# A change to a kernel

A Trainium2 kernel in raw Bass. Each change is traced through the code before it is run; then its result is given, and at the end why.

## The inputs

From the reference program:

~~~python
kernel_name = 'mk_decoder_preln_d1_seqx_r8_f31f26'
~~~

The reference program's inputs, by name, type and shape:

~~~text
x: float32 [16, 128, 128]
ctx_512: float32 [16, 128, 64]
L0_attn_A_log: float32 [128, 16]
L0_attn_D_param: float32 [128]
L0_attn_Wd: float32 [128, 128]
L0_attn_bd: float32 [128]
L0_attn_WB: float32 [128, 16]
L0_attn_bB: float32 [16]
L0_attn_WC: float32 [128, 16]
L0_attn_bC: float32 [16]
L0_attn_Wr: float32 [128, 4]
L0_attn_br: float32 [4]
L0_attn_up_w: float32 [4, 128, 512]
L0_attn_up_b: float32 [4, 512]
L0_attn_down_w: float32 [4, 512, 128]
L0_attn_down_b: float32 [4, 128]
L0_attn_ln_w: float32 [128]
L0_attn_ln_b: float32 [128]
L0_xattn_Wq: float32 [128, 128]
L0_xattn_bq: float32 [128]
L0_xattn_Wk: float32 [64, 128]
L0_xattn_bk: float32 [128]
L0_xattn_Wv: float32 [64, 128]
L0_xattn_bv: float32 [128]
L0_ffn_wg: float32 [128, 8]
L0_ffn_fc1_w: float32 [8, 512, 128]
L0_ffn_fc1_b: float32 [8, 512]
L0_ffn_fc2_w: float32 [8, 512, 128]
L0_ffn_fc2_b: float32 [8, 128]
L0_ffn_ln_gamma: float32 [128]
L0_ffn_ln_beta: float32 [128]
~~~

## The kernel

This version passes the check below. Parts that the changes do not touch are left out, as marked.

~~~python
from contextlib import ExitStack
import concourse.bass as bass
from concourse import mybir
ALU = mybir.AluOpType
ACT = mybir.ActivationFunctionType
AX = mybir.AxisListType
F32 = mybir.dt.float32
BF16 = mybir.dt.bfloat16
U32 = mybir.dt.uint32
I32 = mybir.dt.int32
P = 128
TILES = 16
GT = 4
PG = TILES // GT
GW = GT * P
SIZES = (4, 4, 4, 4)
G = len(SIZES)
START = [sum(SIZES[:g]) for g in range(G)]
TOKENS = TILES * P
NS = 16
UNITS = G * NS
CTXD = 64
E1 = 4
E2 = 8
FT = 4
HID = FT * P
NROW = 2 * NS + 1
CAP = 2 * int(1.25 * ((TOKENS + E2 - 1) // E2))
CT = CAP // P
SLOTS = E2 * CAP
LATE = SIZES[-1] * P
EARLY = CAP - LATE
EARLY_TOKENS = TOKENS - LATE
LT = LATE // P
# ... lines 35 to 37 left out
ROW = P + 1
# ... lines 39 to 42 left out
CLIP_H = 100.0
LOW = -3.0e38
# ... lines 45 to 55 stand in the diff
def mix_at(k, step):
    g, r = divmod(k - NS - 1 - step, NS)
    return g if r == 0 and 0 <= g < G else None
KV_SLOTS = [[NS * (g + 1) + r for r in (11, 12, 14)] for g in range(G - 2)]
KV_SLOTS += [[NS * (G - 1) + r for r in (3, 5, 6)], [NS * (G - 1) + r for r in (10, 14, 15)]]
def kv_at(k, step):
    at_step = [slots[step] for slots in KV_SLOTS]
    return at_step.index(k) if k in at_step else None
LATE_STEPS = {0: 0, 1: 0, 2: 1, 3: 1, 4: 2, 5: 3, 6: 4, 7: 5, 9: 6, 10: 6, 11: 7, 12: 8, 13: 9, 14: 10, 15: 11,
              16: 12, 17: 13, 18: 13, 19: 14, 20: 15, 21: 16, 22: 17}
LATE_PLACES = 20
def att_at(k, step):
    for g in range(G):
# ... lines 69 to 75 stand in the diff
    return range(0, START[2]) if g == 1 else tiles_of(g)
# ... lines 77 to 83 stand in the diff
    return G - 2 if k == FIRSTS_SLOT else next(
        (g for g in range(1, G) if g != G - 2 and att_at(k, 21) == g), None)
def firsts_at(k):
    found = []
    for g in range(1, G):
        first = next(s for s in range(NS * (G + 3)) if places_at(s) == g)
        for n, i in enumerate(counted(g)):
            if k == first + (n // 2 if g < G - 1 else 0):
# ... lines 92 to 100 stand in the diff
    with ExitStack() as st:
        def sb(name, shape, dt=F32):
            return st.enter_context(nc.sbuf_tensor(name, shape, dt))
        def sem(name):
            return st.enter_context(nc.semaphore(name))
# ... lines 106 to 111 left out
        yD = sb("yD", [P, TOKENS])
        acc = sb("acc", [P, TILES, P])
# ... lines 114 to 122 left out
        am = sb("am", [P, GT, P])
        a = sb("a", [P, A_RING, GT, P])
# ... lines 125 to 136 stand in the diff
        fc1raw = hid2[:].rearrange("p a b c -> p (a b c)")[:, 0:E2 * HID].rearrange(
# ... lines 138 to 143 stand in the diff
        yslot = sb("yslot", [P, 2, GW])
        first_y = yD[:, :].rearrange("p (i d) -> p i d", d=P)
        second_y = xT[:, :].rearrange("p (i d) -> p i d", d=P)
        blank = yslot[:].rearrange("p b n -> p (b n)")[:, 0:GT * ROW].rearrange("p (j n) -> p j n", n=ROW)
# ... lines 148 to 150 left out
        slot_no = sb("slot_no", [P, LT])
# ... lines 152 to 170 left out
        ident = sb("ident", [P, P])
        ident_bf = sb("ident_bf", [P, P], BF16)
        tri = sb("tri", [P, P], BF16)
        ones_bf = sb("ones_bf", [P, P], BF16)
        selid = sb("selid", [3 * NROW, NROW], BF16)
        iota8 = sb("iota8", [P, 8])
        nhalf = sb("nhalf", [P, TILES])
        vecs = sb("vecs", [NVEC, P])
        cols = sb("cols", [P, NVEC])
# ... lines 180 to 186 left out
        wv_sb = sb("wv_sb", [CTXD, P])
        wg_sb = sb("wg_sb", [P, E2])
# ... lines 189 to 195 stand in the diff
        vpe = sb("vpe", [P, TILES])
        nmr = sb("nmr", [P, TILES])
# ... lines 198 to 204 left out
        ix = sb("ix", [P, 2, TILES, 8], U32)
        ixf = sb("ixf", [P, 2, TILES, 8])
        dif = sb("dif", [P, 2, TILES, 10])
# ... lines 208 to 214 stand in the diff
        oh_bf = sb("oh_bf", [P, 2, TILES, 8], BF16)
        off = sb("off", [P, TILES + 1, 2, 8])
# ... lines 217 to 224 left out
        bank = [st.enter_context(nc.psum_tensor(f"bank{i}", [P, GW], F32)) for i in range(8)]
        C_BANK, MIX_BANK, DOWN_BANK, ATT_BANK = 1, 2, 5, 7
        PRE_BANK = MIX_BANK
        B_BANKS = (0, 3)
        UP_BANKS = (4, 6)
# ... lines 230 to 232 left out
        ld_moe1, ld_fc, ld_fb, ld_affine = sem("ld_moe1"), sem("ld_fc"), sem("ld_fb"), sem("ld_affine")
        dve_done = sem("dve_done")
# ... lines 235 to 251 left out
        a_done, B_ps, C_ps, y_started, summed = sem("a_done"), sem("B_ps"), sem("C_ps"), sem("y_started"), sem("summed")
        fcT_ps, fcT_done = sem("fcT_ps"), sem("fcT_done")
        ctxT_ps, ctxT_done = sem("ctxT_ps"), sem("ctxT_done")
# ... lines 255 to 261 stand in the diff
        zeroed, scattered = sem("zeroed"), sem("scattered")
# ... lines 263 to 267 left out
        y_sent = [sem(f"y_sent{k}") for k in range(2)]
# ... lines 269 to 275 stand in the diff
            return t[:, p * GW:(p + 1) * GW]
        def quads(p):
            return slice(p * GT, (p + 1) * GT)
        def width(g):
            return SIZES[g] * P
        def grp(t, g):
            return t[:, START[g] * P:START[g] * P + width(g)]
        def gsl(g):
            return slice(START[g], START[g] + SIZES[g])
# ... lines 285 to 298 left out
        def tiles3(t):
            return t.rearrange("p (j n) -> p j n", n=P)
        @block.vector
        def _(v):
            n = [0]
            def do(ins):
                ins.then_inc(dve_done, 1)
                n[0] += 1
                return n[0]
            def link(ins):
                v.wait_ge(dve_done, do(ins))
# ... lines 310 to 444 left out
            def one_hot(dst, sl, k, r):
                shape = [P, sl.stop - sl.start, 8]
                return v.tensor_tensor(dst, ixf[:, k, sl, r:r + 1].to_broadcast(shape),
                                       iota8[:].unsqueeze(1).to_broadcast(shape), ALU.is_equal)
            def route_first(g):
                v.wait_ge(lg_ps[0], g + 1)
                v.wait_ge(ld_w2, 16 * N_W2)
# ... lines 452 to 456 left out
            def inverse_sum(g, k):
                sl = csl(g) if k else gsl(g)
                v.wait_ge(ex_done[k], g if k else g + 1)
# ... lines 460 to 480 stand in the diff
                at["nmx", g] = n[0]
            def add_attention(g):
                v.wait_ge(p_done, g + 1)
                link(v.reciprocal(rps[:, gsl(g)], psums[:, gsl(g)]))
# ... lines 485 to 500 left out
            def choices(g):
                sl = csl(g)
                v.wait_ge(dve_done, at["ixf", 1, g])
# ... lines 504 to 519 left out
            def places(g):
# ... lines 521 to 523 left out
                cum = bank[count_bank(g)][:, 0:2 * ng * 8].rearrange("p (r i e) -> p r i e", r=2, i=ng)
                tot = bank[count_bank(g)][:, 2 * ng * 8:4 * ng * 8].rearrange("p (r i e) -> p r i e", r=2, i=ng)
# ... lines 526 to 585 left out
            def late_spots(g):
                sl = gsl(g)
                v.wait_ge(dve_done, n[0])
                for r, base in enumerate((from_low, from_top)):
                    do(v.tensor_tensor(ahead[:, sl, :] if r else loc[:, 0, sl, :], oh[:, r, sl, :],
                                       base[:].unsqueeze(1).to_broadcast([P, SIZES[g], 8]), ALU.mult))
                v.wait_ge(dve_done, n[0])
                for r, src in enumerate((loc[:, 0, sl, :], ahead[:, sl, :])):
# ... lines 594 to 602 stand in the diff
                if k == PRE0 + 1:
# ... lines 604 to 613 left out
                if (g := pre_at(k, 14)) is not None:
# ... lines 615 to 624 stand in the diff
                if (g := att_at(k, 3)) is not None:
                    ln_stats(x_tok, gsl(g), g, 2)
# ... lines 627 to 652 left out
                around(k)
# ... lines 654 to 659 stand in the diff
            drive(0)
# ... lines 661 to 703 left out
            def take_out(t):
                e, j = t // LT, t % LT
                v.wait_ge(dn2_ps, t + 1)
                if j == 0:
                    v.wait_ge(y_sent[e % 2], 16 * GT * (e // 2 + 1))
                do(v.tensor_tensor(yslot[:, e % 2, j * P:(j + 1) * P], bank[4 + t % 2][:, 0:P],
                                   fb_b[:, e, :], ALU.add))
                at["yslot", t] = n[0]
# ... lines 712 to 756 left out
        def _(sp):
            def load(dst, src, done):
                sp.dma_start(dst, src).then_inc(done, 16)
# ... lines 760 to 762 left out
            for dst, src in ((wd_sb[:], Wd), (Alog_sb[:], A_log), (wbc_sb[:, 0:NS], WB), (wbc_sb[:, NS:2 * NS], WC),
                             (bbc_b[:, 0:NS], everywhere(bB, NS)), (bbc_b[:, NS:2 * NS], everywhere(bC, NS))):
                load(dst, src, ld_w)
            for p in range(1, PG):
                load(x_tok[:, quads(p), :], x[quads(p)].rearrange("b t d -> t b d"), ld_x[p])
# ... lines 768 to 775 stand in the diff
            load(br_b[:], everywhere(br, E1), ld_w2)
            load(wq_sb[:], Wq, ld_w2)
            load(wk_sb[:], Wk, ld_w2)
            load(wv_sb[:], Wv, ld_w2)
            load(wg_sb[:], wg, ld_w2)
            load(ctx_tok[:], ctx.rearrange("b t d -> t b d"), ld_ctx)
            load(fc2[:], fc2_w.rearrange("e (t p) d -> p e t d", p=P), ld_fc)
            for q in range(QN):
# ... lines 784 to 794 stand in the diff
                    sp.wait_ge(dve_done, at["dest", e - 2])
                low = LATE0 + e * LATE
                sp.dma_start(xe_tok[:, e % 2, :, :], slots_in[low:low + LATE, :].rearrange(
                    "(j p) d -> p j d", p=P)).then_inc(ld_xe[e % 2], 16)
            for k in range(2):
                sp.wait_ge(y_sent[k], 16 * GT * (QN // 2))
# ... lines 801 to 804 left out
            for q in range(PG):
                sp.wait_ge(dve_done, at["out", q])
                sp.dma_start(out[quads(q)].rearrange("b t d -> t b d"), acc[:, quads(q), :]).then_inc(stored, 16)
            sp.wait_ge(stored, 16 * PG)
        @block.gpsimd
        def _(pool):
# ... lines 811 to 851 left out
            def inverse_root(sl, g, k):
# ... lines 853 to 861 left out
                pool.tensor_tensor(nmr[:, sl], nmr[:, sl], rstd[:, sl], ALU.mult).then_inc(rstd_done[k], 1)
# ... lines 863 to 877 left out
            def dispatch(r, i):
# ... lines 879 to 884 stand in the diff
                    pool.wait_ge(y_started, pre_of(g) + 1)
                else:
                    pool.wait_ge(summed, k)
                pool.wait_ge(dve_done, at["hc", k])
                pool.tensor_tensor(grp(yD, g), grp(yD, g), read_of(k), ALU.add).then_inc(summed, 1)
# ... lines 890 to 895 stand in the diff
                    inverse_root(slice(GT, TILES), 1, 0)
                if (g := pre_at(k, 5)) is not None and g:
                    split_rows(g)
                if (g := pre_at(k, 13)) is not None:
                    pool.wait_ge(normed[0], g + 1)
                    pool.wait_ge(ld_affine, 16 * N_AFFINE)
                    add_bias(quads(g), 1)
                if (g := pre_at(k, 7)) is not None:
                    pool.wait_ge(sp_ln, g + 1)
                    pool.wait_ge(relu_done, g + 1)
                    pool.tensor_tensor(quad(delta, g), quad(delta, g), z1[:], ALU.add).then_inc(delta_done, 1)
                if (g := pre_at(k, 8)) is not None:
                    pool.wait_ge(delta_done, g + 1)
                    pool.wait_ge(xT_done[0], g + 1)
                    pool.tensor_tensor(quad(u, g), quad(delta, g), quad(xT, g), ALU.mult).then_inc(u_done, 1)
                if (g := pre_at(k, 11)) is not None:
                    pool.wait_ge(dve_done, at["boundmax", g])
                    pool.wait_ge(absx_done, g + 1)
                    pool.tensor_tensor(z2[:], z2[:], absx[:], ALU.mult).then_inc(w_done, 1)
# ... lines 915 to 945 left out
            def send(half, j, to):
                pool.indirect_dma_start(y_rows[:], bass.IndirectOffsetOnAxis(ap=to, axis=0),
                                        yslot[:, half, j * P:(j + 1) * P], None, bounds_check=2 * TOKENS - 1,
                                        oob_is_err=False).then_inc(y_sent[half], 16)
# ... lines 950 to 963 left out
        def _(act):
            def load(dst, src, done):
                act.dma_start(dst, src).then_inc(done, 16)
# ... lines 967 to 970 left out
            act.wait_ge(ld_w, 16 * N_W)
            act.activation(Alog_sb[:], Alog_sb[:], ACT.Exp).then_inc(A_exp, 1)
            act.wait_ge(cols_ps, 1)
            act.activation(cols[:], bank[ATT_BANK][:, 0:NVEC], ACT.Copy).then_inc(cols_done, 1)
            act.wait_ge(cols_done, 1)
            act.wait_ge(const_done, N_CONST)
            def turn(k, g, dst, b):
                act.wait_ge(xT_ps[k], g + 1)
                act.activation(dst, bank[b][:, 0:dst.shape[-1]], ACT.Copy).then_inc(xT_done[k], 1)
# ... lines 980 to 993 left out
            def exp_scores(g, k):
# ... lines 995 to 1008 stand in the diff
                if (g := att_at(k, 1)) is not None:
                    normalize(1, g, gsl(g), acc, acc)
# ... lines 1011 to 1025 left out
                if (g := att_at(k, 10)) is not None:
                    act.wait_ge(dve_done, at["nmx", g])
                    for j, i in enumerate(tiles_of(g)):
                        act.activation(xn[:, i, :], bank[ATT_BANK][:, j * P:(j + 1) * P], ACT.Exp,
                                       bias=nmx[:, i:i + 1], accum_out=psums[:, i:i + 1]
                                       ).then_inc(p_done if j == SIZES[g] - 1 else p_step, 1)
# ... lines 1032 to 1037 left out
                if (g := pre_at(k, 4)) is not None:
# ... lines 1039 to 1041 left out
                    act.activation(z1[:], z0[:], ACT.Ln, bias=1.0).then_inc(sp_ln, 1)
# ... lines 1043 to 1048 left out
                if (g := pre_at(k, 3)) is not None:
# ... lines 1050 to 1052 left out
                    act.activation(z0[:], bank[MIX_BANK][:], ACT.Abs,
                                   bias=cols[:, C_BD:C_BD + 1]).then_inc(sp_exp, 1)
                    act.activation(quad(delta, g), bank[MIX_BANK][:], ACT.Relu,
                                   bias=cols[:, C_BD:C_BD + 1]).then_inc(relu_done, 1)
                if (g := pre_at(k, 7)) is not None:
                    act.wait_ge(rows_ps, g + 1)
                    if g >= 2:
                        act.wait_ge(summed, NS * (g - 1))
                    act.activation(rows[:, g % 2, :], bank[PRE_BANK][0:3 * NROW, 0:GW // 2].bitcast(BF16),
                                   ACT.Copy).then_inc(rows_done, 1)
                if (g := pre_at(k, 6)) is not None:
                    act.wait_ge(sp_ln, g + 1)
                    act.activation(absx[:], quad(xT, g), ACT.Abs).then_inc(absx_done, 1)
# ... lines 1066 to 1077 stand in the diff
                if (g := kv_at(k, 1)) is not None:
                    act.wait_ge(k_ps, g + 1)
                    if g == G - 1:
                        act.wait_ge(dve_done, at["bound", PG - 1])
                    act.activation(keys(g), bank[MIX_BANK][:, 0:width(g)], ACT.Identity,
                                   bias=cols[:, C_BK:C_BK + 1]).then_inc(k_done, 1)
                if (g := kv_at(k, 2)) is not None:
                    act.wait_ge(v_ps, g + 1)
                    act.activation(values(g), tiles3(bank[MIX_BANK][:, 0:width(g)]), ACT.Copy).then_inc(v_done, 1)
                if (g := att_at(k, 5)) is not None:
                    turn(1, g, grp(xT, g), ATT_BANK)
                if (g := att_at(k, 6)) is not None:
                    act.wait_ge(q_ps, g + 1)
                    act.activation(grp(yD, g), bank[ATT_BANK][:, 0:width(g)], ACT.Identity,
                                   bias=cols[:, C_BQ:C_BQ + 1]).then_inc(q_done, 1)
                if (g := att_at(k, 11)) is not None:
                    act.wait_ge(pT_ps, g + 1)
# ... lines 1095 to 1103 stand in the diff
                               ).then_inc(early_T, 1)
            for e in range(E2):
                for f in range(FT):
                    act.wait_ge(up1_ps, e + 1)
                    act.activation(hid1[:, e, f, :], bank[UP_BANKS[e % 2]][:, f * P:(f + 1) * P], ACT.Silu,
                                   bias=cols[:, C_FCB + e * FT + f:C_FCB + e * FT + f + 1]).then_inc(hid1_done, 1)
            def copy_expert(e):
                act.wait_ge(xeT_ps, e + 1)
                if e >= 2:
                    act.wait_ge(up2_ps, FT * (e - 1))
                act.activation(xeT[:, e % 2, :], bank[6 + e % 2][:], ACT.Copy).then_inc(xeT_done, 1)
# ... lines 1115 to 1121 left out
            for e in range(E2):
                for f in range(FT):
# ... lines 1124 to 1129 left out
                    act.activation(hid2[:, e % 2, f, 0:LATE], bank[m % 4][:],
                                   ACT.Silu, bias=cols[:, C_FCB + m:C_FCB + m + 1]).then_inc(hid2_done, 1)
# ... lines 1132 to 1142 left out
        def _(pe):
            pe.wait_ge(const_done, N_CONST)
            pe.wait_ge(ld_vec, 16 * N_VEC)
            pe.transpose(bank[ATT_BANK][:, 0:NVEC], vecs[:], ident[0:NVEC, 0:NVEC]).then_inc(cols_ps, 1)
            read = {MIX_BANK: None, C_BANK: (dve_done, at["hc", UNITS - 1]), ATT_BANK: (cols_done, 1)}
            def claim(b, reader):
                if read[b]:
                    pe.wait_ge(*read[b])
                read[b] = reader
                return bank[b]
# ... lines 1153 to 1166 left out
            def broadcast_row(b, row, g, done):
                p = pre_of(g)
                at_col = START[g] * P - p * GW
                pe.wait_ge(rows_done, p + 1)
# ... lines 1171 to 1191 stand in the diff
                    turn_xn(0, g, quads(g), PRE_BANK)
                if (g := pre_at(k, 3)) is not None:
                    o = claim(MIX_BANK, (relu_done, g + 1))
                    pe.wait_ge(ld_w, 16 * N_W)
# ... lines 1196 to 1218 left out
                if (g := pre_at(k, 13)) is not None:
                    o = claim(PRE_BANK, (dve_done, at["worst", g]))
                    pe.wait_ge(dve_done, at["bound", g])
                    pe.transpose(o[0:1, 0:P], bound[:, g:g + 1], ident[:]).then_inc(worst_ps, 1)
                if 0 <= (e := k - FC_SLOT) < E2:
                    o = claim(ATT_BANK, (fcT_done, e + 1))
                    pe.wait_ge(ld_fc, 16 * N_FC)
                    for f in range(FT):
                        ins = pe.transpose(o[:, f * P:(f + 1) * P], fc1raw[:, e, f, :], ident[:])
                    ins.then_inc(fcT_ps, 1)
                if k >= 0:
# ... lines 1230 to 1276 stand in the diff
                    if e % GT == 0:
# ... lines 1278 to 1282 left out
            def around_attention(k):
# ... lines 1284 to 1289 left out
                if (g := kv_at(k, 1)) is not None:
                    o = claim(MIX_BANK, (k_done, g + 1))
                    pe.matmul(o[:, 0:width(g)], wk_sb[:], ctxT[:, 0:width(g)], start=True, stop=True).then_inc(k_ps, 1)
# ... lines 1293 to 1300 left out
                if (g := att_at(k, 6)) is not None:
                    o = claim(ATT_BANK, (q_done, g + 1))
                    pe.matmul(o[:, 0:width(g)], wq_sb[:], grp(xT, g), start=True, stop=True).then_inc(q_ps, 1)
# ... lines 1304 to 1354 left out
            def early_down(e):
                pe.wait_ge(hid1_done, FT * (e + 1))
                if e == GT:
                    claim(MIX_BANK, None)
                for f in range(FT):
# ... lines 1360 to 1366 stand in the diff
                for f in range(FT):
                    if e >= 2 and f == 0:
                        pe.wait_ge(hid1_done, FT * (e - 1))
# ... lines 1370 to 1375 left out
            def turn_expert(e):
                pe.wait_ge(ld_xe[e % 2], 16 * (e // 2 + 1))
                if e == 0:
                    pe.wait_ge(hid1_done, FT * E2)
# ... lines 1380 to 1458 left out
~~~

## The check

Each version is built for the chip and then run in the instruction-level simulator with its race detector on. The run must end, and the outputs must be finite and agree with the reference within bounds. A version can fail by a data race, a semaphore race, a deadlock, NaN or inf, wrong values, a read of memory that it has not written, or a refusal by the build. The simulator fills memory that was never written with NaN and refuses most reads of bytes that still belong to an earlier tile.

## Change 1, to the kernel above

~~~diff
--- before.py
+++ after.py
@@ -45,11 +45,13 @@
 C_UPB, C_FCB, C_BD, C_D, C_BQ, C_BK = 0, 16, 48, 49, 50, 51
 NVEC = 52
 A_RING, A_BATCH, HC_RING, H_RING = 8, 4, 3, 3
+MT = GT + E1 - 1
+W_RING = 4
+SORTED = MT * P
+ATT_LAG = 25
 PRE0 = -NS
 def tiles_of(g):
     return range(START[g], START[g] + SIZES[g])
-def downs(g, e):
-    return 4 * START[g] + e * SIZES[g]
 def pre_at(k, step):
     p, r = divmod(k - PRE0 - step, NS)
     return p if r == 0 and 0 <= p < PG else None
@@ -69,7 +71,7 @@
         at_step = step if g < G - 2 else LATE_STEPS[step]
         if step >= 21 and g == G - 2:
             at_step = LATE_PLACES + step - 21
-        if k == NS * (g + 1) + 22 + at_step:
+        if k == NS * (g + 1) + ATT_LAG + at_step:
             return g
     return None
 def counted(g):
@@ -77,7 +79,7 @@
 def count_at(k, step):
     g = att_at(k, step)
     return None if g == 0 else g
-FIRSTS_SLOT = NS * G + 22
+FIRSTS_SLOT = NS * G + ATT_LAG
 SECONDS_SLOT = FIRSTS_SLOT + 1
 SECONDS_PARTS = {SECONDS_SLOT + 1: range(0, 2), SECONDS_SLOT + 3: range(2, 10), FIRSTS_SLOT + 9: range(10, 12)}
 def places_at(k):
@@ -92,9 +94,13 @@
                 found.append((g, i))
     return found
 FC_SLOT = 7
+TURN_STEP = 9
+UP_STEP = TURN_STEP + 1
+DOWN_STEP = UP_STEP + 1
+OUT_STEPS = (DOWN_STEP + GT, DOWN_STEP + MT)
 FIRST_SLOT = PRE0
-LAST_SLOT = NS * G + 22 + LATE_STEPS[22]
-EARLY_SLOT = NS * G + 22 + LATE_STEPS[20]
+LAST_SLOT = NS * G + ATT_LAG + LATE_STEPS[22]
+EARLY_SLOT = NS * G + ATT_LAG + LATE_STEPS[20]
 def decoder_layer(nc, x, ctx, A_log, D_param, Wd, bd, WB, bB, WC, bC, Wr, br, up_w, up_b, down_w,
                   down_b, ln_w, ln_b, Wq, bq, Wk, bk, Wv, bv, wg, fc1_w, fc1_b, fc2_w, fc2_b,
                   ln_gamma, ln_beta, out):
@@ -125,12 +131,35 @@
         by_gate = a[:].rearrange("p k j n -> p (k j) n")
         h = sb("h", [P, H_RING, GW])
         hc = sb("hc", [P, HC_RING, GW])
-        hid2 = sb("hid2", [P, 2, FT, CAP])
+        hid2 = sb("hid2", [P, 2, FT, LATE])
         hid = hid2[:, :, :, 0:GW]
         hid1 = hid2[:].rearrange("p a t n -> p (a t n)")[:, 0:E2 * FT * P].rearrange(
             "p (e t n) -> p e t n", e=E2, t=FT)
-        w1 = sb("w1", [P, E1, HID])
-        w2 = sb("w2", [P, E1, FT, P])
+        w1 = sb("w1", [P, W_RING, HID])
+        w2 = sb("w2", [P, W_RING, FT, P])
+        xsT = sb("xsT", [P, SORTED])
+        back = sb("back", [P, GT, P])
+        srt_in = [nc.dram_tensor(f"srt_in{g}", [SORTED, P], F32) for g in range(G)]
+        srt_out = [nc.dram_tensor(f"srt_out{g}", [SORTED, P], F32) for g in range(G)]
+        oh1 = sb("oh1", [P, GT, E1])
+        oh1_bf = sb("oh1_bf", [P, GT, E1], BF16)
+        rows128 = sb("rows128", [P, E1])
+        below = sb("below", [P, E1, E1])
+        count1 = sb("count1", [P, E1])
+        cmp1 = sb("cmp1", [P, E1, E1])
+        tiles1 = sb("tiles1", [P, E1])
+        first1 = sb("first1", [P, E1])
+        past1 = sb("past1", [P, E1])
+        off1 = sb("off1", [P, GT, E1])
+        loc1 = sb("loc1", [P, GT, E1])
+        spos = sb("spos", [P, GT])
+        sposu = sb("sposu", [P, TILES], U32)
+        whose = sb("whose", [P, MT, E1])
+        owner = sb("owner", [P, MT])
+        owner_no = sb("owner_no", [1, G, MT], I32)
+        owner_col = sb("owner_col", [8, 2, MT])
+        bias_of = sb("bias_of", [P, MT, FT, E1])
+        up_bias = sb("up_bias", [P, 2, MT, FT])
         fb_b = w1[:, 0:2, :].rearrange("p a (e d) -> p (a e) d", d=P)
         fc1T = sb("fc1T", [P, E2, HID])
         fc2 = sb("fc2", [P, E2, FT, P])
@@ -138,6 +167,8 @@
             "p (e t d) -> p e t d", e=E2, t=FT)
         xe_early = sb("xe_early", [P, E2, ROW])
         xe_tok = sb("xe_tok", [P, 2, LT, ROW])
+        xs_tok = xe_early[:].rearrange("p e n -> p (e n)")[:, 0:SORTED].rearrange("p (j d) -> p j d", d=P)
+        ys = xe_tok[:].rearrange("p b j n -> p (b j n)")[:, 0:SORTED].rearrange("p (j d) -> p j d", d=P)
         xe_flat = w2[:].rearrange("p e t d -> p (e t d)")
         xeT = xe_flat[:, 0:2 * LATE].rearrange("p (b n) -> p b n", b=2)
         xeT_early = xe_flat[:, 2 * LATE:2 * LATE + LATE0]
@@ -189,7 +220,6 @@
         bbc_b = sb("bbc_b", [P, 2 * NS])
         br_b = sb("br_b", [P, E1])
         bias1 = sb("bias1", [8, P])
-        gT = sb("gT", [8, GW])
         affine = sb("affine", [P, 5, P])
         stats = sb("stats", [P, TILES, 6])
         mv = sb("mv", [P, TILES, 2])
@@ -208,7 +238,6 @@
         ex = sb("ex", [P, 2, TILES, 10])
         zs = sb("zs", [P, 2, TILES])
         rz = sb("rz", [P, 2, TILES])
-        gate = sb("gate", [P, TILES, 8])
         g2 = sb("g2", [P, TILES, 2])
         den = sb("den", [P, TILES])
         oh = sb("oh", [P, 2, TILES, 8])
@@ -255,7 +284,11 @@
         k_ps, k_done, v_ps, v_done = sem("k_ps"), sem("k_done"), sem("v_ps"), sem("v_done")
         lg_ps = [sem(f"lg_ps{k}") for k in range(2)]
         ex_done = [sem(f"ex_done{k}") for k in range(2)]
-        gT_ps, gT_done, init_ps, init_done = sem("gT_ps"), sem("gT_done"), sem("init_ps"), sem("init_done")
+        yT_ps, yrow_done, cnt_ps = sem("yT_ps"), sem("yrow_done"), sem("cnt_ps")
+        cleared, sorted_in, ld_rows = sem("cleared"), sem("sorted_in"), sem("ld_rows")
+        xs_ps, xsT_done, evicted = sem("xs_ps"), sem("xsT_done"), sem("evicted")
+        st_rows, gathered = sem("st_rows"), sem("gathered")
+        ld_wt = [sem(f"ld_wt{r}") for r in range(W_RING)]
         up_ps, hid_done, dn_ps = sem("up_ps"), sem("hid_done"), sem("dn_ps")
         q_ps, q_done, sc_ps, p_step, p_done = sem("q_ps"), sem("q_done"), sem("sc_ps"), sem("p_step"), sem("p_done")
         pT_ps, pT_done, o_ps, cum_ps = sem("pT_ps"), sem("pT_done"), sem("o_ps"), sem("cum_ps")
@@ -269,7 +302,7 @@
         ld_y = [sem(f"ld_y{q}") for q in range(PG)]
         diag_done, sum_ps, stored = sem("diag_done"), sem("sum_ps"), sem("stored")
         block = st.enter_context(nc.Block())
-        N_W, N_W2, N_VEC, N_MOE1, N_FC, N_AFFINE = 6, 6, 6, 3, 2, 5
+        N_W, N_W2, N_VEC, N_MOE1, N_FC, N_AFFINE = 6, 6, 6, 1, 2, 5
         N_CONST = 13
         at = {}
         def quad(t, p):
@@ -460,21 +493,56 @@
                 v.wait_ge(dve_done, at["ixf", k, g])
                 link(v.tensor_reduce(zs[:, k, sl], ex[:, k, sl, 0:8], AX.X, ALU.add))
                 link(v.reciprocal(rz[:, k, sl], zs[:, k, sl]))
-            def gate_first(g):
+            def choose_expert(g):
+                v.wait_ge(dve_done, at["ixf", 0, g])
+                link(v.tensor_tensor(oh1[:], ixf[:, 0, gsl(g), 0:1].to_broadcast([P, GT, E1]),
+                                     iota8[:, 0:E1].unsqueeze(1).to_broadcast([P, GT, E1]), ALU.is_equal))
+                do(v.tensor_copy(oh1_bf[:], oh1[:]))
+                at["oh1", g] = n[0]
+            def sort_places(g):
                 sl = gsl(g)
-                inverse_sum(g, 0)
-                link(one_hot(gate[:, sl, :], sl, 0, 0))
-                do(v.tensor_tensor(gate[:, sl, :], gate[:, sl, :],
-                                   rz[:, 0, sl].unsqueeze(2).to_broadcast([P, SIZES[g], 8]), ALU.mult))
-                at["gate", g] = n[0]
-            def add_expert(g, e):
-                v.wait_ge(dn_ps, downs(g, e + 1))
-                v.wait_ge(init_done, g + 1)
-                v.wait_ge(dve_done, at["acc", g, e - 1] if e else at["gate", g])
+                square = [P, E1, E1]
+                v.wait_ge(cnt_ps, g + 1)
+                cum = bank[MIX_BANK][:, 0:GT * E1].rearrange("p (i e) -> p i e", e=E1)
+                tot = bank[MIX_BANK][:, GT * E1:2 * GT * E1].rearrange("p (i e) -> p i e", e=E1)
+                link(v.tensor_reduce(count1[:], tot.rearrange("p i e -> p e i"), AX.X, ALU.add))
+                link(v.tensor_tensor(cmp1[:], count1[:].unsqueeze(2).to_broadcast(square),
+                                     rows128[:].unsqueeze(1).to_broadcast(square), ALU.is_gt))
+                link(v.tensor_reduce(tiles1[:], cmp1[:], AX.X, ALU.add))
+                link(v.tensor_tensor(cmp1[:], below[:], tiles1[:].unsqueeze(1).to_broadcast(square), ALU.mult))
+                link(v.tensor_reduce(first1[:], cmp1[:], AX.X, ALU.add))
+                link(v.tensor_scalar(off1[:, 0, :], first1[:], float(P), -1.0, ALU.mult, ALU.add))
+                for j in range(GT - 1):
+                    link(v.tensor_tensor(off1[:, j + 1, :], off1[:, j, :], tot[:, j, :], ALU.add))
+                link(v.tensor_tensor(loc1[:], off1[:], cum, ALU.add))
+                at["cnt", g] = n[0]
+                link(v.tensor_tensor(loc1[:], loc1[:], oh1[:], ALU.mult))
+                link(v.tensor_reduce(spos[:], loc1[:], AX.X, ALU.add))
+                link(v.tensor_copy(sposu[:, sl], spos[:]))
+                at["spos", g] = n[0]
+            def sort_owners(g):
+                wide = [P, MT, E1]
+                link(v.tensor_tensor(past1[:], first1[:], tiles1[:], ALU.add))
+                link(v.tensor_tensor(whose[:], iota8[:, 0:MT].unsqueeze(2).to_broadcast(wide),
+                                     past1[:].unsqueeze(1).to_broadcast(wide), ALU.is_ge))
+                link(v.tensor_reduce(owner[:], whose[:], AX.X, ALU.add))
+                link(v.tensor_scalar_min(owner[:], owner[:], float(E1 - 1)))
+                link(v.tensor_copy(owner_no[:, g, :], owner[0:1, :]))
+                at["owner", g] = n[0]
+                do(v.tensor_scalar(owner_col[:, g % 2, :], owner[0:8, :], slot_no[0:8, 0:1], None, ALU.is_equal))
+                link(v.tensor_tensor(whose[:], owner[:].unsqueeze(2).to_broadcast(wide),
+                                     iota8[:, 0:E1].unsqueeze(1).to_broadcast(wide), ALU.is_equal))
+                link(v.tensor_tensor(bias_of[:], whose[:].unsqueeze(2).to_broadcast([P, MT, FT, E1]),
+                                     cols[:, C_UPB:C_UPB + E1 * FT].rearrange("p (e f) -> p f e", f=FT)
+                                     .unsqueeze(1).to_broadcast([P, MT, FT, E1]), ALU.mult))
+                link(v.tensor_reduce(up_bias[:, g % 2, :, :], bias_of[:], AX.X, ALU.add))
+                at["up_bias", g] = n[0]
+            def add_expert(g):
+                v.wait_ge(gathered, 16 * GT * (g + 1))
                 for j, i in enumerate(tiles_of(g)):
-                    do(v.scalar_tensor_tensor(acc[:, i, :], bank[DOWN_BANK][:, j * P:(j + 1) * P],
-                                              gate[:, i, e:e + 1], acc[:, i, :], ALU.mult, ALU.add))
-                at["acc", g, e] = n[0]
+                    do(v.scalar_tensor_tensor(acc[:, i, :], back[:, j, :], rz[:, 0, i:i + 1], acc[:, i, :],
+                                              ALU.mult, ALU.add))
+                at["acc", g] = n[0]
             def row_max(g):
                 v.wait_ge(sc_ps, g + 1)
                 do(v.tensor_reduce(nmx[:, gsl(g)], tiles3(bank[ATT_BANK][:, 0:width(g)]), AX.X, ALU.max, negate=True))
@@ -594,9 +662,8 @@
                     do(v.tensor_reduce(spot[:, r, sl], src, AX.X, ALU.add))
                 v.wait_ge(dve_done, n[0])
             def around(k):
-                for e in range(E1):
-                    if (g := mix_at(k, 4 * e + 9)) is not None:
-                        add_expert(g, e)
+                if (g := mix_at(k, ATT_LAG - 2)) is not None:
+                    add_expert(g)
                 if k == PRE0:
                     v.wait_ge(ld_x[0], 16)
                     ln_stats(x_tok, quads(0), 0, 0)
@@ -615,10 +682,14 @@
                     decide(g)
                 if (g := mix_at(k, 1)) is not None:
                     route_first(g)
+                if (g := mix_at(k, 2)) is not None:
+                    choose_expert(g)
                 if (g := mix_at(k, 4)) is not None:
-                    gate_first(g)
+                    sort_places(g)
+                    sort_owners(g)
+                    inverse_sum(g, 0)
                 if (g := att_at(k, 0)) is not None:
-                    v.wait_ge(dve_done, at["acc", g, E1 - 1])
+                    v.wait_ge(dve_done, at["acc", g])
                     ln_stats(acc, gsl(g), g, 1)
                 if (g := att_at(k, 2)) is not None:
                     add_normed(g)
@@ -654,6 +725,9 @@
             link(v.memset(lg[:], LOW))
             link(v.memset(off[:, 0, :, :], 0.0))
             v.wait_ge(const_done, N_CONST)
+            link(v.tensor_scalar_mul(rows128[:], iota8[:, 0:E1], float(P)))
+            link(v.tensor_tensor(below[:], iota8[:, 0:E1].unsqueeze(1).to_broadcast([P, E1, E1]),
+                                 iota8[:, 0:E1].unsqueeze(2).to_broadcast([P, E1, E1]), ALU.is_lt))
             link(v.tensor_scalar(home[:], iota8[:], float(LATE), float(LATE0), ALU.mult, ALU.add))
             for k in range(FIRST_SLOT, 0):
                 slot(k)
@@ -768,8 +842,6 @@
             for k, t in enumerate((ln_w, ln_b, ln_gamma, ln_beta, bv)):
                 load(affine[:, k, :], everywhere(t, P), ld_affine)
             load(fc1raw, fc1_w.rearrange("e (t p) d -> p e t d", p=P), ld_fc)
-            load(w1[:], up_w.rearrange("e d f -> d e f"), ld_moe1)
-            load(w2[:], down_w.rearrange("e (t p) d -> p e t d", p=P), ld_moe1)
             sp.wait_ge(const_done, N_CONST)
             load(bias1[0:E1, :], down_b, ld_moe1)
             load(wr_sb[:], Wr, ld_w2)
@@ -784,11 +856,35 @@
                 load(slots_in[q * GW:(q + 1) * GW, :].rearrange("(p r) d -> p r d", p=P), blank, zeroed)
             for q in range(2 * PG):
                 load(y_rows[q * GW:(q + 1) * GW, :].rearrange("(p r) d -> p r d", p=P), blank[:, :, 0:P], zeroed)
-            sp.wait_ge(up_ps, G * E1 * FT)
+            for g in range(G):
+                load(srt_in[g][0:GW, :].rearrange("(p r) d -> p r d", p=P), blank[:, :, 0:P], cleared)
+                load(srt_in[g][GW:SORTED, :].rearrange("(p r) d -> p r d", p=P), blank[:, 0:E1 - 1, 0:P], cleared)
+            def weights(g, j, e):
+                t = g * MT + j
+                r = t % W_RING
+                if t >= W_RING:
+                    sp.wait_ge(dn_ps, t - W_RING + 1)
+                load(w1[:, r, :], up_w[bass.ds(e, 1), :, :].rearrange("e d f -> d (e f)"), ld_wt[r])
+                load(w2[:, r, :, :], down_w[bass.ds(e, 1), :, :].rearrange("e (t p) d -> p (e t) d", p=P), ld_wt[r])
+            for g in range(G):
+                sp.wait_ge(dve_done, at["owner", g])
+                for j in range(MT):
+                    if j == W_RING:
+                        sp.wait_ge(sorted_in, 16 * GT * (g + 1))
+                        if g:
+                            sp.wait_ge(xs_ps, g)
+                        load(xs_tok, srt_in[g][:].rearrange("(j p) d -> p j d", p=P), ld_rows)
+                    weights(g, j, sp.value_load(owner_no[0:1, g, j:j + 1], min_val=0, max_val=E1 - 1))
+                for half, (lo, hi) in enumerate(((0, GT), (GT, MT))):
+                    sp.wait_ge(evicted, 2 * g + half + 1)
+                    load(srt_out[g][lo * P:hi * P, :].rearrange("(j p) d -> p j d", p=P), ys[:, lo:hi, :], st_rows)
+            sp.wait_ge(up_ps, G * MT)
             sp.dma_start(fb_b, fc2_b.rearrange("(o e) d -> o e d", o=1).broadcast_to([P, E2, P])).then_inc(ld_fb, 16)
             sp.wait_ge(scattered, 16 * 2 * START[G - 1])
+            sp.wait_ge(xs_ps, G)
             sp.dma_start(xe_early[:], slots_in[0:LATE0, :].rearrange("(e p) d -> p e d", p=P)).then_inc(ld_early, 16)
             sp.wait_ge(scattered, 16 * 2 * TILES)
+            sp.wait_ge(st_rows, 16 * 2 * G)
             for e in range(E2):
                 if e >= 2:
                     sp.wait_ge(xeT_ps, e - 1)
@@ -879,6 +975,23 @@
                 pool.indirect_dma_start(slots_in[:], bass.IndirectOffsetOnAxis(ap=posu[:, r, i:i + 1], axis=0),
                                         xrow[:, i, :], None, bounds_check=SLOTS - 1,
                                         oob_is_err=False).then_inc(scattered, 16)
+            def sort_rows(g):
+                if g == 0:
+                    pool.wait_ge(cleared, 16 * 2 * G)
+                pool.wait_ge(yrow_done, g + 1)
+                pool.wait_ge(dve_done, at["spos", g])
+                for i in tiles_of(g):
+                    pool.indirect_dma_start(srt_in[g][:], bass.IndirectOffsetOnAxis(ap=sposu[:, i:i + 1], axis=0),
+                                            acc[:, i, :], None, bounds_check=SORTED - 1,
+                                            oob_is_err=False).then_inc(sorted_in, 16)
+            def fetch_rows(g):
+                pool.wait_ge(st_rows, 16 * 2 * (g + 1))
+                if g:
+                    pool.wait_ge(dve_done, at["acc", g - 1])
+                for j, i in enumerate(tiles_of(g)):
+                    pool.indirect_dma_start(back[:, j, :], None, srt_out[g][:],
+                                            bass.IndirectOffsetOnAxis(ap=sposu[:, i:i + 1], axis=0),
+                                            bounds_check=SORTED - 1, oob_is_err=False).then_inc(gathered, 16)
             def add_state(k):
                 g = k // NS
                 if k % NS == 0:
@@ -890,6 +1003,10 @@
             for k in range(FIRST_SLOT, LAST_SLOT + 1):
                 if 0 <= k - 1 < UNITS:
                     add_state(k - 1)
+                if (g := mix_at(k, OUT_STEPS[1] + 1)) is not None:
+                    fetch_rows(g)
+                if (g := mix_at(k, 5)) is not None:
+                    sort_rows(g)
                 if k == PRE0:
                     inverse_root(quads(0), 0, 0)
                 if k == PRE0 + 1:
@@ -995,14 +1112,24 @@
                 sl = csl(g) if k else gsl(g)
                 act.wait_ge(dve_done, at["dif", k, g])
                 act.activation(ex[:, k, sl, :], dif[:, k, sl, :], ACT.Exp).then_inc(ex_done[k], 1)
-            def silu(g, i):
-                e, f = i // FT, i % FT
-                m = g * E1 + e
-                act.wait_ge(up_ps, m * FT + f + 1)
-                if f == 0 and m >= 2:
-                    act.wait_ge(dn_ps, downs((m - 2) // E1, (m - 2) % E1 + 1))
-                act.activation(hid[:, m % 2, f, 0:width(g)], bank[UP_BANKS[f % 2]][:, 0:width(g)], ACT.Silu,
-                               bias=cols[:, C_UPB + i:C_UPB + i + 1]).then_inc(hid_done, 1)
+            def silu(g, j):
+                t = g * MT + j
+                act.wait_ge(up_ps, t + 1)
+                if j == 0:
+                    act.wait_ge(dve_done, at["up_bias", g])
+                if t >= 2:
+                    act.wait_ge(dn_ps, t - 1)
+                for f in range(FT):
+                    ins = act.activation(hid[:, t % 2, f, 0:P], bank[UP_BANKS[t % 2]][:, f * P:(f + 1) * P], ACT.Silu,
+                                         bias=up_bias[:, g % 2, j, f:f + 1])
+                ins.then_inc(hid_done, 1)
+            def take_out(g, half):
+                lo, hi = (0, GT) if half == 0 else (GT, MT)
+                act.wait_ge(dn_ps, g * MT + hi)
+                if g:
+                    act.wait_ge(st_rows, 16 * 2 * g)
+                act.activation(ys[:, lo:hi, :], tiles3(bank[DOWN_BANK][:, 0:(hi - lo) * P]), ACT.Copy
+                               ).then_inc(evicted, 1)
             for k in range(FIRST_SLOT, LAST_SLOT + 1):
                 if (g := pre_at(k, 1)) is not None:
                     normalize(0, g, quads(g), xn, x_tok)
@@ -1066,12 +1193,14 @@
                 if 0 <= (e := k - FC_SLOT) < E2:
                     act.wait_ge(fcT_ps, e + 1)
                     act.activation(fc1T[:, e, :], bank[ATT_BANK][:], ACT.Copy).then_inc(fcT_done, 1)
-                if (g := mix_at(k, 6)) is not None:
-                    act.wait_ge(gT_ps, g + 1)
-                    act.activation(gT[:, 0:width(g)], bank[MIX_BANK][0:8, 0:width(g)], ACT.Copy).then_inc(gT_done, 1)
-                if (g := mix_at(k, 8)) is not None:
-                    act.wait_ge(init_ps, g + 1)
-                    act.activation(acc[:, gsl(g), :], tiles3(bank[MIX_BANK][:, 0:width(g)]), ACT.Copy).then_inc(init_done, 1)
+                if (g := mix_at(k, 1)) is not None:
+                    act.wait_ge(yT_ps, g + 1)
+                    act.activation(acc[:, gsl(g), :], tiles3(bank[MIX_BANK][:]), ACT.Copy).then_inc(yrow_done, 1)
+                if (g := mix_at(k, TURN_STEP)) is not None:
+                    act.wait_ge(xs_ps, g + 1)
+                    for half, (lo, hi) in enumerate(((0, GT), (GT, MT))):
+                        act.activation(xsT[:, lo * P:hi * P], bank[UP_BANKS[half]][:, 0:(hi - lo) * P], ACT.Copy
+                                       ).then_inc(xsT_done, 1)
                 if (g := kv_at(k, 0)) is not None:
                     act.wait_ge(ctxT_ps, g + 1)
                     act.activation(ctxT[:, 0:width(g)], bank[MIX_BANK][0:CTXD, 0:width(g)], ACT.Copy).then_inc(ctxT_done, 1)
@@ -1095,9 +1224,12 @@
                     act.activation(grp(xT, g), bank[ATT_BANK][:, 0:width(g)], ACT.Copy).then_inc(pT_done, 1)
                 if (g := att_at(k, 15)) is not None:
                     turn(2, g, grp(xT, g), ATT_BANK)
-                for i in range(E1 * FT):
-                    if (g := mix_at(k, i)) is not None:
-                        silu(g, i)
+                for j in range(MT):
+                    if (g := mix_at(k, UP_STEP + j)) is not None:
+                        silu(g, j)
+                for half in range(2):
+                    if (g := mix_at(k, OUT_STEPS[half])) is not None:
+                        take_out(g, half)
             for h2 in range(EQ):
                 act.wait_ge(early_ps, h2 + 1)
                 act.activation(xeT_early[:, h2 * GW:(h2 + 1) * GW], bank[B_BANKS[h2]][:], ACT.Copy
@@ -1171,21 +1303,30 @@
                 pe.matmul(bank[b][:, 0:width(g)], selid[:, row:row + 1].to_broadcast([3 * NROW, P]),
                           rows[:, p % 2, at_col:at_col + width(g)],
                           start=True, stop=True).then_inc(done, 1)
-            def up(g, i):
-                e, f = i // FT, i % FT
-                m = (g * E1 + e) * FT + f
-                if m >= 2:
-                    pe.wait_ge(hid_done, m - 1)
-                pe.matmul(bank[UP_BANKS[f % 2]][:, 0:width(g)], w1[:, e, f * P:(f + 1) * P], grp(yD, g),
-                          start=True, stop=True).then_inc(up_ps, 1)
-            def down(g, e, j):
-                m = g * E1 + e
-                pe.wait_ge(hid_done, (m + 1) * FT)
-                if j == 0 and m:
-                    pe.wait_ge(dve_done, at["acc", (m - 1) // E1, (m - 1) % E1])
+            def up(g, j):
+                t = g * MT + j
+                b = bank[UP_BANKS[t % 2]]
+                pe.wait_ge(xsT_done, 2 * (g + 1))
+                pe.wait_ge(ld_wt[t % W_RING], 32 * (t // W_RING + 1))
+                if t >= 2:
+                    pe.wait_ge(hid_done, t - 1)
                 for f in range(FT):
-                    ins = pe.matmul(bank[DOWN_BANK][:, j * P:(j + 1) * P], hid[:, m % 2, f, j * P:(j + 1) * P],
-                                    w2[:, e, f, :], start=(f == 0), stop=(f == FT - 1))
+                    ins = pe.matmul(b[:, f * P:(f + 1) * P], w1[:, t % W_RING, f * P:(f + 1) * P],
+                                    xsT[:, j * P:(j + 1) * P], start=True, stop=True)
+                ins.then_inc(up_ps, 1)
+            def down(g, j):
+                t = g * MT + j
+                o = bank[DOWN_BANK][:, j % GT * P:(j % GT + 1) * P]
+                pe.wait_ge(hid_done, t + 1)
+                if j == 0 and g:
+                    pe.wait_ge(evicted, 2 * g)
+                if j == GT:
+                    pe.wait_ge(evicted, 2 * g + 1)
+                pe.matmul(o, owner_col[0:E1, g % 2, j:j + 1].to_broadcast([E1, P]), bias1[0:E1, :],
+                          start=True, stop=False)
+                for f in range(FT):
+                    ins = pe.matmul(o, hid[:, t % 2, f, 0:P], w2[:, t % W_RING, f, :],
+                                    start=False, stop=(f == FT - 1))
                 ins.then_inc(dn_ps, 1)
             def around(k):
                 if (g := pre_at(k, 2)) is not None:
@@ -1230,47 +1371,44 @@
                     around_attention(k)
                     around_mixture(k)
             def next_up(k):
-                for i in range(E1 * FT):
-                    if (g := mix_at(k, i)) is not None:
-                        if i == 0:
-                            pe.wait_ge(ld_moe1, 16 * N_MOE1)
-                            pe.wait_ge(summed, NS * (g + 1))
-                        up(g, i)
+                for j in range(MT):
+                    if (g := mix_at(k, UP_STEP + j)) is not None:
+                        up(g, j)
             def around_mixture(k):
                 if (g := mix_at(k, 0)) is not None:
                     o = claim(MIX_BANK, (dve_done, at["lg", 0, g]))
                     pe.wait_ge(ld_w2, 16 * N_W2)
-                    for j in range(SIZES[g]):
-                        i = START[g] + j
-                        if j == 0:
-                            pe.wait_ge(summed, NS * (g + 1))
+                    pe.wait_ge(summed, NS * (g + 1))
+                    for j, i in enumerate(tiles_of(g)):
                         ins = pe.matmul(o[:, j * E1:(j + 1) * E1], yD[:, i * P:(i + 1) * P], wr_sb[:],
                                         start=True, stop=True)
                     ins.then_inc(lg_ps[0], 1)
-                if (g := mix_at(k, 6)) is not None:
-                    o = claim(MIX_BANK, (gT_done, g + 1))
-                    pe.wait_ge(dve_done, at["gate", g])
-                    for j in range(SIZES[g]):
-                        ins = pe.transpose(o[0:8, j * P:(j + 1) * P], gate[:, START[g] + j, :], ident[:])
-                    ins.then_inc(gT_ps, 1)
-                for half in range(2):
-                    if (g := mix_at(k, 7 + half)) is None:
-                        continue
-                    o = bank[MIX_BANK] if half else claim(MIX_BANK, (init_done, g + 1))
-                    if half == 0:
-                        pe.wait_ge(gT_done, g + 1)
-                    for j in range(half * SIZES[g] // 2, (half + 1) * SIZES[g] // 2):
-                        i = START[g] + j
-                        pe.matmul(o[:, j * P:(j + 1) * P], yD[:, i * P:(i + 1) * P], ident[:],
-                                  start=True, stop=False)
-                        ins = pe.matmul(o[:, j * P:(j + 1) * P], gT[:, j * P:(j + 1) * P], bias1[:],
-                                        start=False, stop=True)
-                    if half:
-                        ins.then_inc(init_ps, 1)
-                for e in range(E1):
-                    for j in range(GT):
-                        if (g := mix_at(k, 4 * e + 5 + j)) is not None and j < SIZES[g]:
-                            down(g, e, j)
+                if (g := mix_at(k, 1)) is not None:
+                    o = claim(MIX_BANK, (yrow_done, g + 1))
+                    for j, i in enumerate(tiles_of(g)):
+                        ins = pe.transpose(o[:, j * P:(j + 1) * P], yD[:, i * P:(i + 1) * P], ident[:])
+                    ins.then_inc(yT_ps, 1)
+                if (g := mix_at(k, 3)) is not None:
+                    o = claim(MIX_BANK, (dve_done, at["cnt", g]))
+                    pe.wait_ge(dve_done, at["oh1", g])
+                    pe.matmul(o[:, 0:GT * E1], tri[:], oh1_bf[:].rearrange("p i e -> p (i e)"), start=True, stop=True)
+                    pe.matmul(o[:, GT * E1:2 * GT * E1], ones_bf[:], oh1_bf[:].rearrange("p i e -> p (i e)"),
+                              start=True, stop=True).then_inc(cnt_ps, 1)
+                if (g := mix_at(k, TURN_STEP)) is not None:
+                    pe.wait_ge(ld_rows, 16 * (g + 1))
+                    if g:
+                        pe.wait_ge(hid_done, MT * g)
+                    else:
+                        pe.wait_ge(ld_moe1, 16 * N_MOE1)
+                    for j in range(MT):
+                        ins = pe.transpose(bank[UP_BANKS[j // GT]][:, j % GT * P:(j % GT + 1) * P],
+                                           xs_tok[:, j, :], ident[:])
+                    ins.then_inc(xs_ps, 1)
+                for j in range(MT):
+                    if (g := mix_at(k, DOWN_STEP + j)) is not None:
+                        if j == 0:
+                            pe.wait_ge(dve_done, at["up_bias", g])
+                        down(g, j)
             def turn_early():
                 pe.wait_ge(ld_early, 16)
                 for e in range(E2):
@@ -1360,7 +1498,7 @@
                     ins = pe.matmul(bank[EARLY_BANKS[e // GT]][:, e % GT * P:(e % GT + 1) * P], hid1[:, e, f, :],
                                     fc2[:, e, f, :], start=(f == 0), stop=(f == FT - 1))
                 ins.then_inc(dn1_ps, 1)
-            pe.wait_ge(dve_done, at["acc", G - 1, E1 - 1])
+            pe.wait_ge(dve_done, at["acc", G - 1])
             for e in range(E2):
                 if e % GT == 0:
                     pe.wait_ge(early_T, e // GT + 1)
~~~

### Trace

1. Diff by hunk.
 - Constants: MT=7, W_RING=4, SORTED=896, ATT_LAG=25 in place of 22; UP_STEP=10, DOWN_STEP=11, OUT_STEPS=(15,18).
 - Buffers: hid2 narrows; w1 and w2 become rings; xsT, back, srt_in, srt_out and the sort scratch are new; xs_tok overlays xe_early, ys overlays xe_tok; gT and gate go.
 - Semaphores: gT and init ones go; cleared, sorted_in, ld_rows, xs_ps, xsT_done, evicted, st_rows, gathered, ld_wt[4], yT_ps, yrow_done and cnt_ps arrive; N_MOE1=1.
 - DVE: choose_expert, sort_places, sort_owners, one add_expert per group.
 - SP: clears, register-addressed weight loads, row load, row stores, a changed `up_ps` count before fb_b and extra waits before the xe loads.
 - Pool: sort_rows, fetch_rows. ACT: new silu, take_out, y rows, xsT copies. PE: new up, down, transposes, counts.

2. Sizes. CAP=640, LATE=512. hid2 holds 2*4*512=4096 elements. hid1 needs 8*4*128=4096 and fc1raw 8*512=4096, both exact. xs_tok takes 896 of 8*129=1032; ys takes 896 of 2*4*129=1032. Space: hid2 gives back 4096 B, gT 2048, gate 512. xsT adds 3584, back 2048, the scratch about 1.5 KB. Net growth is some hundreds of bytes; the total cannot be formed.

3. Is seven tiles enough? 512 tokens over four experts, each rounded up to 128, give at most 4+3=7. tiles1 counts thresholds 0,128,256,384 below the count: 0→0, 128→1, 129→2, 512→4, a correct ceiling. below[e,m] is m<e, so first1 is an exclusive prefix. off1 starts at 128*first-1 and gains tot per tile, which suits an inclusive cum. The making of tri is left out. Each dependent DVE operation stands behind `link`, as the same-engine read-after-write needs.

4. Owners. owner[m] counts experts with first+tiles<=m, so empty experts are skipped and spare tiles clamp to 3. For tiles (2,0,1,2): past=(2,2,3,5), owners 0,0,2,3,3,3,3. Correct. owner_col compares with slot_no[0:8,0:1]; its filling is left out, though a [P, LT] slot number with column 0 equal to the partition fits. The bias product has three free dimensions, and cols is laid out as e*FT+f, matching C_UPB. DVE reads cols after ACT results that follow `act.wait_ge(cols_done, 1)`.

5. Gate algebra. Before: y + gate*(expert) + gate*down_b. Now the bias matmul with `start=True` adds down_b inside the expert row and `rz[:, 0, i:i + 1]` scales it. The top choice has exponent 1, so its gate is rz. Equal. The five matmuls of a column range run without another start in between, so no accumulation bit is cleared under them.

6. Sorted rows. Are spare rows NaN? Both clears cover 0:512 and 512:896 (three rows per partition, matching `blank[:, 0:E1 - 1, 0:P]`), and Pool waits cleared at 16*2*4=128, all of them. Scatter(g) follows yrow_done and spos. SP waits sorted_in 64(g+1). Could group 1's increments meet group 0's wait? Pool runs fetch_rows(0) at slot 17+19=36 and sort_rows(1) at 17+5+16=38; fetch_rows(0) waits for st_rows 32, which depends on that row load. No.

7. Row load. xs_tok is reloaded after `sp.wait_ge(xs_ps, g)`. The PE waits ld_rows 16(g+1) with one DMA outstanding. ACT rewrites xsT after xs_ps g+1; it had already waited for the last up_ps of the former group. Banks 4 and 6 are rewritten after hid_done 7g.

8. Weight ring. t=0..3 load freely; t=4 waits dn_ps 1, t=7 waits 4, t=27 waits 24. Tile t-4 is then consumed, and its up waited for 32*(t//4), so both loads of the former round had landed. Intermediate DMA counts cannot mislead here. Does SP hang? At j=4 it issues the row load before waiting for dn_ps 1, so down(0,0) can run. The AP `"e d f -> d (e f)"` joins a size-one e to f; destination [128,512] agrees. Whether the builder folds it is not printed, nor is its register supply for 28 value_loads.

9. Output tiles. down(g,0) waits evicted 2g and down(g,4) waits 2g+1, so bank 5 is not overwritten early. ys: take_out waits st_rows 32g. The stores read halves after evicted 2g+half+1. fetch waits 32(g+1); group g+1's stores cannot contribute before group g's are complete, because eviction waits 32g. back is guarded by `at["acc", g - 1]`, and add_expert waits gathered 64(g+1), ordering the scatter's acc reads too.

10. Cross-engine order at mix step 15. PE down(4) waits for ACT take_out half 0, which stands behind silu(5), which needs up(5). If next_up(k) followed around_mixture(k) for the same k, this would be a cycle. The calling line is left out. Its name suggests that it issues the following slot's up, which puts up(5) in step 14; it then waits only hid_done for tile 3. silu(5) needs down(3), also step 14. With next_up before the mixture in its own slot it closes too. At step 9 the transposes precede up(0) under either of these two arrangements. No cycle is shown.

11. MIX_BANK. Claims at mix 0, 1 and 3 name lg, yrow_done and cnt as readers. DVE consumes cnt at step 4, after `cnt_ps`; later claims wait for it. at["cnt"] is taken after the last read of cum and tot. oh1_bf is rewritten after the former cnt_ps wait.

12. The lag of 25: add_expert runs at 40+16g, attention step 0 at 41+16g, last slot 106. Slots for KV stay; keys(2) comes at 53 and values(2) at 54, while group 0's last attention products also fall near there. The layout of keys and values is left out, so nothing is concluded.

13. Two-deep owner_col and up_bias: rewritten for g+2 at slot 53+16g, after add_expert(g) at 40+16g, whose gathered wait implies that downs and silus of g are done.

14. Tail. fb_b over w1 waits up_ps 28. xe_early waits xs_ps 4; xe_tok waits st_rows 128. xeT in w2 and hid1 in hid2 follow the last acc or take_out. bias1 is its only ld_moe1 load, matching N_MOE1=1. No wait lost with gT or init leaves an unguarded reader.

15. Weighing: no printed fault follows. The riskiest new access is the weight ring reuse, closed by `sp.wait_ge(dn_ps, t - W_RING + 1)`. Residual risk lies in the hidden call place of next_up (deadlock) and the hidden key/value layout. The forecast is a pass.

Verdict before the run: it passes the check (chance of passing: 71 in 100).

### Result

The version passed the check. It also gave the right result on a Trainium2 chip.

## Why change 1 passed

A near version deadlocked:

~~~text
DeadlockException: Deadlock detected!
simulate(): machine quiescent with 35 timeline(s) still parked — deadlock:
  core 0 I-12718: parked on SemWait { wait: SyncWait { sync_type: semaphore, id: 181, ant_name: Some("evicted"), wait_mode: sem_ge_imm, wait_value: Some(2), wait_reg: None }, receive_overhead_ns: 0 }
  core 0 I-13349: parked on SemWait { wait: SyncWait { sync_type: semaphore, id: 112, ant_name: Some("dve_done"), wait_mode: sem_ge_imm, wait_value: Some(226), wait_reg: None }, receive_overhead_ns: 35 }
[cut]
~~~

From that version to this one:

~~~diff
--- before.py
+++ after.py
@@ -1194,7 +1194,7 @@
                     act.wait_ge(fcT_ps, e + 1)
                     act.activation(fc1T[:, e, :], bank[ATT_BANK][:], ACT.Copy).then_inc(fcT_done, 1)
-                if (g := mix_at(k, 0)) is not None:
+                if (g := mix_at(k, 1)) is not None:
                     act.wait_ge(yT_ps, g + 1)
-                    act.activation(acc[:, gsl(g), :], tiles3(bank[DOWN_BANK][:]), ACT.Copy).then_inc(yrow_done, 1)
+                    act.activation(acc[:, gsl(g), :], tiles3(bank[MIX_BANK][:]), ACT.Copy).then_inc(yrow_done, 1)
                 if (g := mix_at(k, TURN_STEP)) is not None:
                     act.wait_ge(xs_ps, g + 1)
@@ -1319,6 +1319,6 @@
                 o = bank[DOWN_BANK][:, j % GT * P:(j % GT + 1) * P]
                 pe.wait_ge(hid_done, t + 1)
-                if j == 0:
-                    pe.wait_ge(yrow_done, g + 1)
+                if j == 0 and g:
+                    pe.wait_ge(evicted, 2 * g)
                 if j == GT:
                     pe.wait_ge(evicted, 2 * g + 1)
@@ -1384,8 +1384,8 @@
                                         start=True, stop=True)
                     ins.then_inc(lg_ps[0], 1)
-                    if g:
-                        pe.wait_ge(evicted, 2 * g)
+                if (g := mix_at(k, 1)) is not None:
+                    o = claim(MIX_BANK, (yrow_done, g + 1))
                     for j, i in enumerate(tiles_of(g)):
-                        ins = pe.transpose(bank[DOWN_BANK][:, j * P:(j + 1) * P], yD[:, i * P:(i + 1) * P], ident[:])
+                        ins = pe.transpose(o[:, j * P:(j + 1) * P], yD[:, i * P:(i + 1) * P], ident[:])
                     ins.then_inc(yT_ps, 1)
                 if (g := mix_at(k, 3)) is not None:
~~~

The place most easily broken is where PE first needs an earlier group's output tiles evicted. `mix_at(k, step)` puts a step of group g in slot 17+16g+step.

The near version transposed the y rows into `bank[DOWN_BANK]` at mix step 0, behind `pe.wait_ge(evicted, 2 * g)`. For g=1 that is slot 33 and value 2. The second `evicted` increment comes from ACT's `take_out(0, 1)` at step 18, slot 35, after `act.wait_ge(dn_ps, g * MT + hi)`, value 7. The seventh `dn_ps` increment is `down(0, 6)` at step 17, slot 34, later on the same PE stream. PE waits for work that it has yet to issue, on every schedule. The message names `evicted` with wait_value 2, I-12718. The `dve_done` 226 wait cannot be mapped from printed lines and is likely a follower.

In the passing version the transposes go to `MIX_BANK` at step 1 under `claim(MIX_BANK, (yrow_done, g + 1))`. The eviction wait moves to `if j == 0 and g:` in `down`, slot 28+16g. For g=1 that is slot 44, after slots 34 and 35. It still keeps PE off bank 5 until ACT has emptied it.

The rule comes from the code: a wait on an in-order stream must not need an increment that depends on a later instruction of that stream.

The trace in hindsight. The forecast was right. Step 9 decided it, noting that `down(g,0)` waits `evicted` 2g. It never placed that wait against `take_out(g-1, 1)`: slot 28+16g against 19+16g. Step 10 tested only the cycle inside one group.

Step 10 is false in one phrase: "it then waits only hid_done for tile 3". `up` also waits `xsT_done` and `ld_wt[t % W_RING]`. For t=5 the latter is 64 on slot 1, whose load needs `dn_ps` 2, given by `down(0,1)` at step 12, so no cycle results.

Steps 4, 10 and 12 rested on left-out lines: the filling of `slot_no`, the call place of `next_up`, and the layout of keys and values. Step 8 left the register supply and folded access pattern open. The simulator and chip passes settle these for this version.

To carry over. When a software-pipelined kernel gives a PSUM bank a new user with a wait on its eviction, compute the slot of that wait and the slot of the last same-engine instruction that the eviction depends on, across neighbouring groups.
